# A change to a kernel

A Trainium2 kernel in raw Bass. Each change is traced through the code before it is run; then its result is given, and at the end why.

## The inputs

From the reference program:

~~~python
kernel_name = 'mk_flamingo_gated_d1_seqx_r4_98ec34'
~~~

The reference program's inputs, by name, type and shape:

~~~text
x: float32 [4, 512, 512]
ctx_512: float32 [4, 512, 128]
g_xattn: float32 [1]
g_ffn: float32 [1]
L0_xattn_Wq: float32 [128, 128]
L0_xattn_Wk: float32 [128, 128]
L0_xattn_gamma_raw: float32 []
L0_ffn_router_w: float32 [512, 8]
L0_ffn_gate_up_w: float32 [8, 512, 512]
L0_ffn_down_w: float32 [8, 256, 512]
L0_ffn_shared_gate_w: float32 [512, 256]
L0_ffn_shared_up_w: float32 [512, 256]
L0_ffn_shared_down_w: float32 [256, 512]
~~~

## The kernel

This version passes the check below. Parts that the changes do not touch are left out, as marked.

~~~python
from contextlib import ExitStack
import concourse.bass as bass
from concourse import mybir
F32 = mybir.dt.float32
F16 = mybir.dt.float16
BF16 = mybir.dt.bfloat16
I32 = mybir.dt.int32
U32 = mybir.dt.uint32
U8 = mybir.dt.uint8
I8 = mybir.dt.int8
ALU = mybir.AluOpType
ACT = mybir.ActivationFunctionType
AX_X = mybir.AxisListType.X
P = 128
EPS = 1e-5
TOP_K_RATIO = 0.3
HEADS = 4
BIG = 1e30
COUNTS = 5
Z_START = 0.52
def flamingo_gated_block(nc, x, ctx_in, g_xattn, g_ffn, wq, wk, gamma_raw, router_w, gate_up_w, down_w,
                         sh_gate_w, sh_up_w, sh_down_w, out):
    B, N, D = x.shape
    C = ctx_in.shape[2]
    E, _, F2 = gate_up_w.shape
    I = F2 // 2
    T = B * N
    RT = N // P
    GRP = P // RT
    DC = D // P
    IC = I // P
    CAP = T // P
    COLS = E * CAP
    MT = 2 * T // P + E - 1
    ROW = D + E
    SCALE = 1.0 / (float(C // HEADS) ** 0.5 * HEADS)
    KTH = max(1, int(N * TOP_K_RATIO))
    WIN = 8
    AIM = KTH - WIN / 2 - 0.5
    SHARE = (2, 1, 1, 1)
    DENS = N * 0.348
    SAMPLE = N // 2
    OWN = 2
    STRIDES = (1.1, 0.7, 0.6, 0.3)
    XG = 4
    assert C == P and N == D == 512 and COLS == P and F2 == 512 and RT == 4 and B == 4
    EARLY = -(-(2 * 2 * N - E * (P - 1)) // P)
    PLAN = ((0, EARLY), (EARLY, MT))
    assert EARLY == 9 and MT == 39
    PARTS = ((0, 0, 2), (0, 2, 4), (1, 0, 4), (2, 0, 4), (3, 0, 4))
    def part_of(b, i):
        return [n for n, (bb, lo, hi) in enumerate(PARTS) if b == bb and lo <= i < hi][0]
    JOBS = ([("S", n) for n in range(2 * RT)] + [("M", t) for t in range(4)]
            + [("S", n) for n in range(2 * RT, 3 * RT)] + [("M", t) for t in range(4, 7)]
            + [("S", n) for n in range(3 * RT, 4 * RT)] + [("M", t) for t in range(7, MT)])
    NJ = len(JOBS)
    def is_m(j):
        return JOBS[j][0] == "M"
    def m_count(j):
        return sum(1 for kind, _ in JOBS[:j] if kind == "M")
    def x_slot(j):
        kind, n = JOBS[j]
        return n % RT if kind == "S" else 2 + n % 2
    def job_of(kind, n):
        return JOBS.index((kind, n))
    def s_count_like(j):
        return sum(1 for k in range(j) if JOBS[k][0] == "S" and k % 2 == j % 2)
    def shared_before(j):
        last = [n for kind, n in JOBS[:j] if kind == "S"]
        return last[-1] if last and j - job_of("S", last[-1]) <= RT else None
# ... lines 71 to 73 left out
    x2_rows = nc.dram_tensor("x2_rows", (T + P, ROW), F32).ap()
    with ExitStack() as stack:
        def sb(name, shape, dt=F32):
            return stack.enter_context(nc.sbuf_tensor(name, shape, dt))
        def sem(name):
            return stack.enter_context(nc.semaphore(name))
        w_gu = sb("w_gu", [P, E * DC * F2])
        w_dn = sb("w_dn", [P, E * IC * D])
# ... lines 82 to 84 left out
        sim = sb("sim", [P, B, RT, N])
        tmp = sb("tmp", [P, RT, N])
        ge_words = sb("ge_words", [P, N])
        junk = sb("junk", [P, RT - min(SHARE), N], I8)
        xs = sb("xs", [P, 2, RT, D])
        x2 = sb("x2", [P, RT, D])
        xT = sb("xT", [P, RT, DC, P])
        xg = sb("xg", [P, XG, ROW])
        y_sb = sb("y_sb", [P, 2, D])
        silu = sb("silu", [P, I])
        h = sb("h", [P, I])
        hT = sb("hT", [P, 2, IC, P])
# ... lines 97 to 141 left out
        msumx = sb("msumx", [P, COLS], BF16)
        tab_f = sb("tab_f", [P, P])
        unused = sb("unused", [P, MT - EARLY])
        col_v = sb("col_v", [P, 4])
        el_b = sb("el_b", [P, 1], BF16)
        place = sb("place", [P, MT - EARLY])
        part_i = sb("part_i", [P, 3], I32)
        cols = sb("cols", [P, 8])
        part, r_of, e_of, thr_col, spare = cols[:, 0:1], cols[:, 1:2], cols[:, 2:3], cols[:, 3:5], cols[:, 5:6]
        idx = sb("idx", [P, MT], I32)
        etab = sb("etab", [1, MT], I32)
        oh_e = sb("oh_e", [P, MT, E], BF16)
        p_t = sb("p_t", [P, XG])
        p_junk = sb("p_junk", [P, XG, E])
        ident = sb("ident", [P, P])
        upper = sb("upper", [P, P], BF16)
        ones = sb("ones", [P, P], BF16)
        iota = sb("iota", [P, P])
        iota8 = iota[:, 0:E]
        iota_h = sb("iota_h", [P, P], F16)
        f_b = [stack.enter_context(nc.psum_tensor(f"front{n}", [P, 512], F32)) for n in range(2)]
        x_b = stack.enter_context(nc.psum_tensor("turned_x", [P, 512], F32))
        h_b = stack.enter_context(nc.psum_tensor("turned_h", [P, 512], F32))
        y_b = [stack.enter_context(nc.psum_tensor(f"down{n}", [P, 512], F32)) for n in range(2)]
        g_b = [stack.enter_context(nc.psum_tensor(f"gate_up{n}", [P, 512], F32)) for n in range(2)]
# ... lines 167 to 174 left out
        in_slot = tmp[:, 2, :].bitcast(F16).rearrange("p (n r) -> p n r", r=P)
        in_col = tmp[:, 3, :].bitcast(F16).rearrange("p (n c) -> p n c", c=COLS)
        zeros = xg[:, 0, :]
        ge = ge_words[:, :].bitcast(U8).rearrange("p (i n) -> p i n", i=RT)
        def sim_bank(n):
            if n < 2 * RT:
                return (f_b[0], f_b[1], y_b[0], y_b[1], g_b[0], g_b[1], f_b[0], f_b[1])[n]
            if n < 3 * RT:
                return (y_b[0], y_b[1], g_b[0], g_b[1])[n % RT]
            return x_b
        def rank_bank(b):
            return (x_b if b == 0 else f_b[0])[:, 0:RT * E]
# ... lines 187 to 192 left out
        exw_in = sem("exw_in")
# ... lines 194 to 229 left out
        at_ps = sem("at_ps")
# ... lines 231 to 238 left out
        x2t_ps = sem("x2t_ps")
# ... lines 240 to 257 left out
        place_ready = sem("place_ready")
        table_ps = sem("table_ps")
        table_used = sem("table_used")
        idx_ps = sem("idx_ps")
        plan_ready = sem("plan_ready")
        gu_ps = sem("gu_ps")
        silu_ready = sem("silu_ready")
        h_ready = sem("h_ready")
        ht_ps = sem("ht_ps")
        ht_done = sem("ht_done")
        y_ps = sem("y_ps")
        y_done = sem("y_done")
# ... lines 270 to 274 left out
        rows_out = [sem(f"rows_out_{b}") for b in range(B)]
        payload_out = [sem(f"payload_out_{b}") for b in range(B)]
        base_out = [sem(f"base_out_{b}") for b in range(B)]
# ... lines 278 to 286 left out
            def load_ctx(b):
                sp.dma_start(ctx_sb[:, b], ctx_v[b]).then_inc(ctx_loaded[b], 16)
# ... lines 289 to 374 left out
        def _(pool):
            steps = [0]
            G = nc.gpsimd
            def link(ins):
                steps[0] += 1
                ins.then_inc(pool_step, 1)
                pool.wait_ge(pool_step, steps[0])
# ... lines 382 to 397 left out
            def root_of_rows(b):
                pool.wait_ge(ln_in, b + 1)
                G.tensor_tensor(lnout[:, b % 2], lnin[:, b % 2], half[:, 1], ALU.pow).then_inc(ln_out, 1)
# ... lines 401 to 407 left out
            def shared(j):
                n = JOBS[j][1]
                pool.wait_ge(y_done, j + 1)
                pool.wait_ge(base_out[n // RT], 16)
                G.dma_start(out_v[n // RT][:, n % RT], y_sb[:, j % 2], accum_op=ALU.add).then_inc(shared_out[j % 2], 16)
            def gather(t):
                if t == 0:
                    pool.wait_ge(plan_ready, 1)
                    for b in range(2):
                        pool.wait_ge(rows_out[b], 16)
                        pool.wait_ge(payload_out[b], 16)
                    pool.wait_ge(dummy_out, 32)
                if t == EARLY:
                    pool.wait_ge(plan_ready, 2)
                    for b in range(2, B):
                        pool.wait_ge(rows_out[b], 16)
                        pool.wait_ge(payload_out[b], 16)
                if t >= XG:
                    pool.wait_ge(xt_ps, t - XG + 1)
                    pool.wait_ge(p_ready, t - XG + 1)
                G.indirect_dma_start(out=xg[:, t % XG, :], out_offset=None,
                                     in_=x2_rows[0:2 * N, :] if t < EARLY else x2_rows[:, :],
                                     in_offset=bass.IndirectOffsetOnAxis(ap=idx[:, t:t + 1], axis=0)
                                     ).then_inc(gathered[t % XG], 16)
            def scatter(t):
                j = job_of("M", t)
                pool.wait_ge(y_done, j + 1)
                if t == 0:
                    for m in range(2):
                        pool.wait_ge(shared_out[m], 16 * RT)
                else:
                    pool.wait_ge(scattered, 16 * t)
                if t == EARLY:
                    for m in range(2):
                        pool.wait_ge(shared_out[m], 16 * 2 * RT)
                G.indirect_dma_start(out=out[0:2 * N, :] if t < EARLY else out[:, :],
                                     out_offset=bass.IndirectOffsetOnAxis(ap=idx[:, t:t + 1], axis=0),
                                     in_=y_sb[:, j % 2, :], in_offset=None, compute_op=ALU.add
                                     ).then_inc(scattered, 16)
            root_of_rows(0)
# ... lines 448 to 490 left out
            shared(20)
            shared(21)
            shared(22)
            for t in range(7, MT - 6):
                if t + XG < MT:
                    gather(t + XG)
                scatter(t)
            gather(37)
            gather(38)
            scatter(33)
            scatter(34)
            scatter(35)
            scatter(36)
            scatter(37)
            scatter(38)
        @block.scalar
        def _(act):
            A = nc.scalar
            values, logits = [0], [0]
            def turned_ctx(b):
                act.wait_ge(ctxT_ps, b + 1)
                A.copy(ctxT[b], x_b[:, :]).then_inc(ctxT_ready, 1)
            def turned_q(b):
                act.wait_ge(qT_ps, b + 1)
                A.copy(qT[b], h_b[:, :]).then_inc(qT_ready, 1)
            def sim_of(b, i):
                n = RT * b + i
# ... lines 518 to 578 left out
            def silu_of(j):
                act.wait_ge(gu_ps, j + 1)
                if j:
                    act.wait_ge(h_ready, j)
                if is_m(j):
                    t = JOBS[j][1]
                    act.wait_ge(p_ready, t + 1)
                    A.activation(silu[:, :], g_b[j % 2][:, 0:I], ACT.Silu,
                                 scale=p_t[:, t % XG:t % XG + 1]).then_inc(silu_ready, 1)
                else:
                    A.activation(silu[:, :], g_b[j % 2][:, 0:I], ACT.Silu).then_inc(silu_ready, 1)
            def turned_h(j):
                act.wait_ge(ht_ps, m_count(j) + 1)
                if j >= 2:
                    act.wait_ge(y_ps, j - 1)
                A.copy(hT[:, j % 2], h_b[:, 0:I].rearrange("p (c t) -> p c t", c=IC)).then_inc(ht_done, 1)
            def turned_rows(t):
                j = job_of("M", t)
                act.wait_ge(xt_ps, t + 1)
                act.wait_ge(gu_ps, slot_uses_before(j))
                before = shared_before(j)
                if before is not None:
                    act.wait_ge(logitT_ps, before // RT + 1)
                A.copy(xT[:, x_slot(j)], x_b[:, :].rearrange("p (c t) -> p c t", c=DC)).then_inc(xt_done, 1)
            def y_of(j):
                act.wait_ge(y_ps, j + 1)
                if j >= 2:
                    if is_m(j - 2):
                        act.wait_ge(scattered, 16 * m_count(j - 1))
                    else:
                        act.wait_ge(shared_out[j % 2], 16 * s_count_like(j))
                A.activation(y_sb[:, j % 2], y_b[j % 2][:, :], ACT.Copy, scale=gates[:, 1:2]).then_inc(y_done, 1)
            act.dma_start(wqk[:, 0], wq).then_inc(wqk_in, 16)
            act.dma_start(wqk[:, 1], wk).then_inc(wqk_in, 16)
            act.wait_ge(scal_in, 48)
            A.activation(scal_t[0:1, 3:4], scal[0:1, 0:1], ACT.Silu)
            A.activation(scal_t[0:1, 0:2], scal[0:1, 0:2], ACT.Tanh)
            A.activation(scal_t[0:1, 2:3], scal[0:1, 2:3], ACT.Tanh, scale=0.5).then_inc(scal_ready, 1)
            act.wait_ge(gates_bc, 1)
            A.copy(gates[:, 0:3], g_b[1][:, 0:3]).then_inc(gates_ready, 1)
            turned_ctx(0)
            turned_q(0)
# ... lines 621 to 766 left out
            y_of(18)
            silu_of(20)
            turned_rows(7)
            turned_rows(8)
            silu_of(21)
            y_of(19)
            silu_of(22)
            silu_of(23)
            silu_of(24)
            turned_rows(9)
            y_of(20)
            y_of(21)
            turned_rows(10)
            turned_h(23)
            y_of(22)
            turned_h(24)
            silu_of(25)
            silu_of(26)
            y_of(23)
            turned_h(25)
            y_of(24)
            turned_rows(11)
            turned_h(26)
            y_of(25)
            for j in range(27, NJ - 6):
                silu_of(j)
                if j + 1 < NJ:
                    turned_rows(JOBS[j + 1][1])
                y_of(j - 1)
                turned_h(j)
            silu_of(49)
            turned_rows(34)
            y_of(48)
            turned_h(49)
            silu_of(50)
            turned_rows(35)
            y_of(49)
            turned_h(50)
            silu_of(51)
            turned_rows(36)
            y_of(50)
            turned_h(51)
            silu_of(52)
            turned_rows(37)
            y_of(51)
            turned_h(52)
            silu_of(53)
            y_of(52)
            turned_h(53)
            turned_rows(38)
            y_of(53)
            silu_of(54)
            turned_h(54)
            y_of(54)
        @block.tensor
        def _(pe):
            TE = nc.tensor
# ... lines 824 to 891 left out
            def table(b):
                pe.wait_ge(slot_oh, b + 1)
                for n in range(2 * RT):
                    mm = TE.matmul(f_b[0][:, 0:P], in_col[:, n], in_slot[:, n], start=(n == 0), stop=(n == 2 * RT - 1))
                mm.then_inc(table_ps, 1)
            def count_pairs(g):
                pe.wait_ge(msum_ready, g + 1)
                TE.matmul(f_b[1][:, 0:1], msumx[:, :], ones[:, 0:1], start=True, stop=True).then_inc(n_ps, 1)
            def order_columns(g):
                pe.wait_ge(elig_ready, g + 1)
                TE.matmul(f_b[1][:, 0:1], upper[:, :], el_b[:, :], start=True, stop=True).then_inc(pos_ps, 1)
            def name_rows(g):
                lo, hi = PLAN[g]
                pe.wait_ge(place_ready, g + 1)
                pe.wait_ge(table_used, 2 * g + 2)
                TE.matmul(f_b[1][:, 0:hi - lo], tab_f[:, :], place[:, 0:hi - lo], start=True, stop=True)
                TE.matmul(f_b[1][:, 64:64 + hi - lo], e_of.to_broadcast([P, P]), place[:, 0:hi - lo], start=True,
                          stop=True).then_inc(idx_ps, 1)
            experts = {}
            def load_expert(t):
                if t == 0:
                    pe.wait_ge(plan_ready, 1)
                if t == EARLY:
                    pe.wait_ge(plan_ready, 2)
                experts[t] = pe.value_load(etab[0:1, t:t + 1], min_val=0, max_val=E - 1)
            def turn_rows(t):
                load_expert(t)
                pe.wait_ge(gathered[t % XG], 16 * (t // XG + 1))
                if t:
                    pe.wait_ge(xt_done, t)
                for c in range(DC):
                    mm = TE.transpose(x_b[:, c * P:(c + 1) * P], xg[:, t % XG, c * P:(c + 1) * P], ident[:, :])
                mm.then_inc(xt_ps, 1)
            def up(j):
                kind, n = JOBS[j]
                if j >= 2:
                    pe.wait_ge(h_ready, j - 1)
                if kind == "S":
                    pe.wait_ge(x2t_done, n + 1)
                    if n == 0:
                        pe.wait_ge(shw_in, 48)
                else:
                    pe.wait_ge(xt_done, n + 1)
                    if n == 0:
                        pe.wait_ge(exw_in, 2 * 16 * E)
                if kind == "S":
                    for f in range(F2 // P):
                        for c in range(DC):
                            mm = TE.matmul(g_b[j % 2][:, f * P:(f + 1) * P], w_shgu[:, c, f * P:(f + 1) * P],
                                           xT[:, x_slot(j), c], start=(c == 0), stop=(c == DC - 1))
                else:
                    for c in range(DC):
                        mm = TE.matmul(g_b[j % 2][:, :], xT[:, x_slot(j), c],
                                       w_gu[:, bass.ds(experts[n] * (DC * F2) + c * F2, F2)], start=(c == 0),
                                       stop=(c == DC - 1))
                mm.then_inc(gu_ps, 1)
            def turn_h(j):
                pe.wait_ge(h_ready, j + 1)
                if m_count(j):
                    pe.wait_ge(ht_done, m_count(j))
                for c in range(IC):
                    mm = TE.transpose(h_b[:, c * P:(c + 1) * P], h[:, c * P:(c + 1) * P], ident[:, :])
                mm.then_inc(ht_ps, 1)
            def down(j):
                kind, n = JOBS[j]
                if kind == "S":
                    pe.wait_ge(h_ready, j + 1)
                else:
                    pe.wait_ge(ht_done, m_count(j) + 1)
                if j >= 2:
                    pe.wait_ge(y_done, j - 1)
                for c in range(IC):
                    if kind == "S":
                        w = w_shdn[:, c, :]
                    else:
                        w = w_dn[:, bass.ds(experts[n] * (IC * D) + c * D, D)]
                    mm = TE.matmul(y_b[j % 2][:, :], hT[:, j % 2, c], w, start=(c == 0), stop=(c == IC - 1))
                mm.then_inc(y_ps, 1)
            warm(0, 7)
            turn_ctx(0)
# ... lines 972 to 1163 left out
            order_columns(1)
            pe.wait_ge(rank_used, 4)
            table(3)
            turn_rows(7)
            name_rows(1)
            down(19)
            turn_rows(8)
            down(20)
            up(23)
            up(24)
            turn_rows(9)
            down(21)
            up(25)
            turn_h(23)
            turn_rows(10)
            down(22)
            up(26)
            turn_h(24)
            down(23)
            turn_h(25)
            down(24)
            turn_rows(11)
            turn_h(26)
            down(25)
            for j in range(27, NJ - 6):
                up(j)
                if j + 1 < NJ:
                    turn_rows(JOBS[j + 1][1])
                down(j - 1)
                turn_h(j)
            up(49)
            turn_rows(34)
            down(48)
            turn_h(49)
            up(50)
            turn_rows(35)
            down(49)
            turn_h(50)
            up(51)
            turn_rows(36)
            down(50)
            turn_h(51)
            up(52)
            turn_rows(37)
            down(51)
            turn_h(52)
            up(53)
            down(52)
            turn_h(53)
            turn_rows(38)
            down(53)
            up(54)
            turn_h(54)
            down(54)
        @block.vector
        def _(dve):
            steps = [0]
            tables = [0]
            V = nc.vector
            def link(ins):
                steps[0] += 1
                ins.then_inc(vector_step, 1)
                dve.wait_ge(vector_step, steps[0])
            def columns():
# ... lines 1228 to 1230 left out
                link(V.tensor_copy(r_of, part_i[:, 2:3]))
                V.tensor_copy(e_of, part_i[:, 1:2])
                V.tensor_scalar(thr_col[:, 0:1], r_of, float(P), float(P), ALU.mult, ALU.add)
                V.tensor_scalar(thr_col[:, 1:2], r_of, float(P), 1.0, ALU.mult, ALU.add)
                V.tensor_scalar(spare, part, float(T + 1), None, ALU.add)
            def row_stats(b):
                dve.wait_ge(x_in[b], 16)
                for i in range(RT):
                    ins = V.bn_stats(statx[:, i], xs[:, b % 2, i])
                link(ins)
                row_spread(b)
            def row_spread(b):
                for i in range(RT):
                    ins = V.bn_aggr(mvx[:, b % 2, i], statx[:, i])
                link(ins)
                V.tensor_scalar(lnin[:, b % 2], mvx[:, b % 2, :, 1], EPS, None, ALU.add).then_inc(ln_in, 1)
            def row_affine(b):
                dve.wait_ge(ln_out, b + 1)
# ... lines 1249 to 1445 left out
            def add_table(b):
                dve.wait_ge(table_ps, b + 1)
                ps = f_b[0][:, 0:P]
                if b == 0:
                    V.tensor_copy(tab_f[:, :], ps).then_inc(table_used, 1)
                else:
                    dve.wait_ge(table_used, b)
                    if b >= 2:
                        dve.wait_ge(idx_ps, 1)
                    V.tensor_tensor(tab_f[:, :], tab_f[:, :], ps, ALU.add).then_inc(table_used, 1)
            def sum_pairs(g):
                q = (2 * g + 1) % 2
                dve.wait_ge(mask_ready, 2 * g + 2)
                V.tensor_copy(msumx[:, :].rearrange("p (e r) -> p e r", e=E),
                              mpre[:, q, RT].unsqueeze(2).to_broadcast([P, E, CAP])).then_inc(msum_ready, 1)
            def choose_columns(g):
                dve.wait_ge(n_ps, g + 1)
                if g == 0:
                    link(V.tensor_scalar(col_v[:, 0:1], f_b[1][:, 0:1], thr_col[:, 0:1], None, ALU.is_ge))
                else:
                    link(V.scalar_tensor_tensor(col_v[:, 0:1], f_b[1][:, 0:1], thr_col[:, 1:2], col_v[:, 2:3],
                                                ALU.is_ge, ALU.mult))
                V.tensor_copy(el_b[:, :], col_v[:, 0:1]).then_inc(elig_ready, 1)
            def place_columns(g):
                lo, hi = PLAN[g]
                dve.wait_ge(pos_ps, g + 1)
                if g:
                    dve.wait_ge(idx_ps, g)
                link(V.tensor_copy(col_v[:, 1:2], f_b[1][:, 0:1]))
                V.tensor_scalar(place[:, 0:hi - lo], iota[:, 0:hi - lo], col_v[:, 1:2], col_v[:, 0:1],
                                ALU.is_equal, ALU.mult).then_inc(place_ready, 1)
                if g == 0:
                    link(V.scalar_tensor_tensor(col_v[:, 3:4], col_v[:, 1:2], float(hi - lo), col_v[:, 0:1],
                                                ALU.is_lt, ALU.mult))
                    link(V.tensor_scalar(col_v[:, 2:3], col_v[:, 3:4], -1.0, 1.0, ALU.mult, ALU.add))
            def read_plan(g):
                lo, hi = PLAN[g]
                dve.wait_ge(idx_ps, g + 1)
                link(V.tensor_scalar(unused[:, 0:hi - lo], f_b[1][:, 0:hi - lo], 0.0, spare, ALU.is_equal, ALU.mult))
                V.scalar_tensor_tensor(idx[:, lo:hi], f_b[1][:, 0:hi - lo], 1.0, unused[:, 0:hi - lo], ALU.subtract, ALU.add)
                V.tensor_copy(etab[:, lo:hi], f_b[1][0:1, 64:64 + hi - lo])
                V.tensor_tensor(oh_e[:, lo:hi], f_b[1][:, 64:64 + hi - lo].unsqueeze(2).to_broadcast([P, hi - lo, E]),
                                iota8.unsqueeze(1).to_broadcast([P, hi - lo, E]), ALU.is_equal).then_inc(plan_ready, 1)
                dve.wait_ge(plan_ready, g + 1)
            def weight_of(t):
                r = t % XG
                dve.wait_ge(gathered[r], 16 * (t // XG + 1))
                if t >= XG:
                    dve.wait_ge(h_ready, job_of("M", t - XG) + 1)
                V.scalar_tensor_tensor(p_junk[:, r], xg[:, r, D:ROW], 1.0, oh_e[:, t],
                                       ALU.mult, ALU.mult, accum_out=p_t[:, r:r + 1]).then_inc(p_ready, 1)
            def gate(j):
                dve.wait_ge(silu_ready, j + 1)
                if is_m(j):
                    t = JOBS[j][1]
                    dve.wait_ge(p_ready, t + 1)
                    if t:
                        dve.wait_ge(ht_ps, t)
                    V.scalar_tensor_tensor(h[:, :], g_b[j % 2][:, I:F2], p_t[:, t % XG:t % XG + 1], silu[:, :],
                                           ALU.mult, ALU.mult).then_inc(h_ready, 1)
                else:
                    if j >= 2:
                        dve.wait_ge(y_ps, j - 1)
                    V.tensor_tensor(hT[:, j % 2].rearrange("p c t -> p (c t)"), g_b[j % 2][:, I:F2], silu[:, :],
                                    ALU.mult).then_inc(h_ready, 1)
# ... lines 1511 to 1683 left out
            gate(20)
            choose_columns(1)
            place_columns(1)
            add_table(3)
            read_plan(1)
            gate(21)
            gate(22)
            gate(23)
            weight_of(9)
            weight_of(10)
            gate(24)
            for j in range(25, NJ - 6):
                gate(j)
                t = JOBS[j][1]
                if t + 2 < MT:
                    weight_of(t + 2)
            gate(49)
            weight_of(35)
            weight_of(36)
            gate(50)
            weight_of(37)
            weight_of(38)
            gate(51)
            gate(52)
            gate(53)
            gate(54)
_INS = ["x", "ctx_512", "g_xattn", "g_ffn", "L0_xattn_Wq", "L0_xattn_Wk", "L0_xattn_gamma_raw", "L0_ffn_router_w",
        "L0_ffn_gate_up_w", "L0_ffn_down_w", "L0_ffn_shared_gate_w", "L0_ffn_shared_up_w", "L0_ffn_shared_down_w"]
def kernel(**inputs):
    import numpy as _np
    import concourse.bacc as _bacc
    from concourse import mybir as _mybir
    from concourse.bass_utils import run_bass_kernel_spmd as _run
    nc = _bacc.Bacc("TRN2", target_bir_lowering=False, num_devices=1)
    arrays, args = {}, []
    for name in _INS:
        a = _np.ascontiguousarray(inputs[name])
        if a.size == 1:
            a = a.reshape(1, 1)
        arrays[f"in_{name}_dram"] = a
        args.append(nc.dram_tensor(f"in_{name}_dram", a.shape, _mybir.dt.from_np(a.dtype), kind="ExternalInput").ap())
    b, n, d = inputs["x"].shape
    out = nc.dram_tensor("out_dram", (b * n + 128, d), _mybir.dt.from_np(_np.dtype("float32")), kind="ExternalOutput").ap()
    flamingo_gated_block(nc, *args, out)
    r = _run(nc, [arrays], core_ids=[0])
    return r.results[0]["out_dram"][:b * n].reshape(b, n, d)
~~~

## The check

Each version is built for the chip and then run in the instruction-level simulator with its race detector on. The run must end, and the outputs must be finite and agree with the reference within bounds. A version can fail by a data race, a semaphore race, a deadlock, NaN or inf, wrong values, a read of memory that it has not written, or a refusal by the build. The simulator fills memory that was never written with NaN and refuses most reads of bytes that still belong to an earlier tile.

## Change 1, to the kernel above

~~~diff
--- before.py
+++ after.py
@@ -31,7 +31,9 @@
     IC = I // P
     CAP = T // P
     COLS = E * CAP
-    MT = 2 * T // P + E - 1
+    UNIT = P // 4
+    MIX = 9
+    MT = 34
     ROW = D + E
     SCALE = 1.0 / (float(C // HEADS) ** 0.5 * HEADS)
     KTH = max(1, int(N * TOP_K_RATIO))
@@ -45,8 +47,14 @@
     XG = 4
     assert C == P and N == D == 512 and COLS == P and F2 == 512 and RT == 4 and B == 4
     EARLY = -(-(2 * 2 * N - E * (P - 1)) // P)
-    PLAN = ((0, EARLY), (EARLY, MT))
-    assert EARLY == 9 and MT == 39
+    FULL = -(-(2 * T - E * (P - 1)) // P)
+    PLAN = ((0, EARLY), (EARLY, FULL))
+    UNITS = 4 * MIX
+    assert EARLY == 9 and FULL == 25 and MT == FULL + MIX
+    assert (2 * T - E) // UNIT + E - 4 * FULL <= UNITS
+    MIXED = (10, 13, 16, 19, 22, 25, 28, 31, 33)
+    def column_of(t):
+        return FULL + MIXED.index(t) if t in MIXED else t - sum(1 for m in MIXED if m < t)
     PARTS = ((0, 0, 2), (0, 2, 4), (1, 0, 4), (2, 0, 4), (3, 0, 4))
     def part_of(b, i):
         return [n for n, (bb, lo, hi) in enumerate(PARTS) if b == bb and lo <= i < hi][0]
@@ -54,6 +62,8 @@
             + [("S", n) for n in range(2 * RT, 3 * RT)] + [("M", t) for t in range(4, 7)]
             + [("S", n) for n in range(3 * RT, 4 * RT)] + [("M", t) for t in range(7, MT)])
     NJ = len(JOBS)
+    def mixed_at(j):
+        return MIXED.index(JOBS[j][1]) if JOBS[j][0] == "M" and JOBS[j][1] in MIXED else None
     def is_m(j):
         return JOBS[j][0] == "M"
     def m_count(j):
@@ -142,14 +152,15 @@
         msumx = sb("msumx", [P, COLS], BF16)
         tab_f = sb("tab_f", [P, P])
         unused = sb("unused", [P, MT - EARLY])
-        col_v = sb("col_v", [P, 4])
+        col_v = sb("col_v", [P, 9])
         el_b = sb("el_b", [P, 1], BF16)
-        place = sb("place", [P, MT - EARLY])
+        place = sb("place", [P, FULL - EARLY])
         part_i = sb("part_i", [P, 3], I32)
-        cols = sb("cols", [P, 8])
-        part, r_of, e_of, thr_col, spare = cols[:, 0:1], cols[:, 1:2], cols[:, 2:3], cols[:, 3:5], cols[:, 5:6]
+        cols = sb("cols", [P, 10])
+        part, r_of, e_of, thr_col, spare = cols[:, 0:1], cols[:, 1:2], cols[:, 2:3], cols[:, 3:4], cols[:, 4:5]
+        dump, thr_u = cols[:, 5:6], cols[:, 6:10]
         idx = sb("idx", [P, MT], I32)
-        etab = sb("etab", [1, MT], I32)
+        etab = sb("etab", [1, FULL], I32)
         oh_e = sb("oh_e", [P, MT, E], BF16)
         p_t = sb("p_t", [P, XG])
         p_junk = sb("p_junk", [P, XG, E])
@@ -175,6 +186,19 @@
         in_slot = tmp[:, 2, :].bitcast(F16).rearrange("p (n r) -> p n r", r=P)
         in_col = tmp[:, 3, :].bitcast(F16).rearrange("p (n c) -> p n c", c=COLS)
         zeros = xg[:, 0, :]
+        tmp_flat = tmp[:, :, :].rearrange("p i n -> p (i n)")
+        place_q = tmp[:, 1, 0:4 * UNITS].rearrange("p (q u) -> p q u", q=4)
+        place_u = tmp[:, 1, 4 * UNITS:5 * UNITS]
+        after_u = tmp[:, 1, 5 * UNITS:6 * UNITS]
+        own4 = tmp[:, 1, 6 * UNITS:6 * UNITS + 4]
+        first4 = tmp[:, 1, 6 * UNITS + 4:6 * UNITS + 8]
+        row_f = tmp[:, 3, 0:MIX]
+        twin = tmp[:, 3, 16:16 + MIX]
+        idx_s = tmp[:, 3, 32:32 + MIX].bitcast(I32)
+        etab_u = tmp[0:1, 3, 64:64 + UNITS].bitcast(I32)
+        unit_gu = sim[:, :, :, :].rearrange("p b i n -> p b (i n)")
+        unit_dn = xs[:, :, :, :].rearrange("p q (a c) d -> p (q a) (c d)", c=2)
+        fold_m = x2[:, :, :].rearrange("p i d -> p (i d)")
         ge = ge_words[:, :].bitcast(U8).rearrange("p (i n) -> p i n", i=RT)
         def sim_bank(n):
             if n < 2 * RT:
@@ -260,6 +284,15 @@
         table_used = sem("table_used")
         idx_ps = sem("idx_ps")
         plan_ready = sem("plan_ready")
+        share_ready = sem("share_ready")
+        unit_ps = sem("unit_ps")
+        twin_ps = sem("twin_ps")
+        twins_done = sem("twins_done")
+        scatter_ready = sem("scatter_ready")
+        gu_staged = sem("gu_staged")
+        dn_staged = sem("dn_staged")
+        fold_ps = sem("fold_ps")
+        folded = sem("folded")
         gu_ps = sem("gu_ps")
         silu_ready = sem("silu_ready")
         h_ready = sem("h_ready")
@@ -427,11 +460,16 @@
                     pool.wait_ge(p_ready, t - XG + 1)
                 G.indirect_dma_start(out=xg[:, t % XG, :], out_offset=None,
                                      in_=x2_rows[0:2 * N, :] if t < EARLY else x2_rows[:, :],
-                                     in_offset=bass.IndirectOffsetOnAxis(ap=idx[:, t:t + 1], axis=0)
+                                     in_offset=bass.IndirectOffsetOnAxis(ap=idx[:, column_of(t):column_of(t) + 1], axis=0)
                                      ).then_inc(gathered[t % XG], 16)
             def scatter(t):
                 j = job_of("M", t)
                 pool.wait_ge(y_done, j + 1)
+                m = mixed_at(j)
+                rows = idx[:, column_of(t):column_of(t) + 1] if m is None else idx_s[:, m:m + 1]
+                if m is not None:
+                    pool.wait_ge(folded, m + 1)
+                    pool.wait_ge(scatter_ready, 1)
                 if t == 0:
                     for m in range(2):
                         pool.wait_ge(shared_out[m], 16 * RT)
@@ -441,7 +479,7 @@
                     for m in range(2):
                         pool.wait_ge(shared_out[m], 16 * 2 * RT)
                 G.indirect_dma_start(out=out[0:2 * N, :] if t < EARLY else out[:, :],
-                                     out_offset=bass.IndirectOffsetOnAxis(ap=idx[:, t:t + 1], axis=0),
+                                     out_offset=bass.IndirectOffsetOnAxis(ap=rows, axis=0),
                                      in_=y_sb[:, j % 2, :], in_offset=None, compute_op=ALU.add
                                      ).then_inc(scattered, 16)
             root_of_rows(0)
@@ -491,18 +529,10 @@
             shared(20)
             shared(21)
             shared(22)
-            for t in range(7, MT - 6):
+            for t in range(7, MT):
                 if t + XG < MT:
                     gather(t + XG)
                 scatter(t)
-            gather(37)
-            gather(38)
-            scatter(33)
-            scatter(34)
-            scatter(35)
-            scatter(36)
-            scatter(37)
-            scatter(38)
         @block.scalar
         def _(act):
             A = nc.scalar
@@ -608,6 +638,19 @@
                     else:
                         act.wait_ge(shared_out[j % 2], 16 * s_count_like(j))
                 A.activation(y_sb[:, j % 2], y_b[j % 2][:, :], ACT.Copy, scale=gates[:, 1:2]).then_inc(y_done, 1)
+            def stage_down(m, g):
+                if m == 0 and g == 0:
+                    act.wait_ge(plan_ready, 2)
+                    act.wait_ge(exw_in, 2 * 16 * E)
+                    act.wait_ge(base_out[2], 16)
+                    act.wait_ge(base_out[3], 16)
+                if m and g == 0:
+                    act.wait_ge(y_ps, job_of("M", MIXED[m - 1]) + 1)
+                e = act.value_load(etab_u[0:1, 4 * m + g:4 * m + g + 1], min_val=0, max_val=E - 1)
+                A.copy(unit_dn[:, g], w_dn[:, bass.ds(e * (IC * D), IC * D)]).then_inc(dn_staged, 1)
+            def folded_y(j):
+                act.wait_ge(fold_ps, mixed_at(j) + 1)
+                A.copy(y_sb[:, j % 2], f_b[0][:, :]).then_inc(folded, 1)
             act.dma_start(wqk[:, 0], wq).then_inc(wqk_in, 16)
             act.dma_start(wqk[:, 1], wk).then_inc(wqk_in, 16)
             act.wait_ge(scal_in, 48)
@@ -767,57 +810,42 @@
             y_of(18)
             silu_of(20)
             turned_rows(7)
-            turned_rows(8)
             silu_of(21)
             y_of(19)
             silu_of(22)
+            turned_rows(8)
+            y_of(20)
             silu_of(23)
+            turned_h(23)
             silu_of(24)
+            y_of(21)
             turned_rows(9)
-            y_of(20)
-            y_of(21)
-            turned_rows(10)
-            turned_h(23)
+            stage_down(0, 0)
             y_of(22)
             turned_h(24)
+            stage_down(0, 1)
             silu_of(25)
-            silu_of(26)
+            turned_rows(10)
             y_of(23)
+            y_of(24)
             turned_h(25)
-            y_of(24)
-            turned_rows(11)
-            turned_h(26)
-            y_of(25)
-            for j in range(27, NJ - 6):
+            stage_down(0, 2)
+            stage_down(0, 3)
+            for j in range(26, NJ):
                 silu_of(j)
                 if j + 1 < NJ:
                     turned_rows(JOBS[j + 1][1])
+                if mixed_at(j - 2) is not None:
+                    folded_y(j - 2)
                 y_of(j - 1)
                 turned_h(j)
-            silu_of(49)
-            turned_rows(34)
-            y_of(48)
-            turned_h(49)
-            silu_of(50)
-            turned_rows(35)
-            y_of(49)
-            turned_h(50)
-            silu_of(51)
-            turned_rows(36)
-            y_of(50)
-            turned_h(51)
-            silu_of(52)
-            turned_rows(37)
-            y_of(51)
-            turned_h(52)
-            silu_of(53)
-            y_of(52)
-            turned_h(53)
-            turned_rows(38)
-            y_of(53)
-            silu_of(54)
-            turned_h(54)
-            y_of(54)
+                for k in (1, 2):
+                    m = mixed_at(j - k)
+                    if m is not None and m + 1 < MIX:
+                        for g in (2 * k - 2, 2 * k - 1):
+                            stage_down(m + 1, g)
+            y_of(NJ - 1)
+            folded_y(NJ - 1)
         @block.tensor
         def _(pe):
             TE = nc.tensor
@@ -900,22 +928,54 @@
             def order_columns(g):
                 pe.wait_ge(elig_ready, g + 1)
                 TE.matmul(f_b[1][:, 0:1], upper[:, :], el_b[:, :], start=True, stop=True).then_inc(pos_ps, 1)
+            def order_units():
+                pe.wait_ge(share_ready, 1)
+                TE.matmul(f_b[1][:, 1:2], upper[:, :], el_b[:, :], start=True, stop=True).then_inc(unit_ps, 1)
             def name_rows(g):
                 lo, hi = PLAN[g]
                 pe.wait_ge(place_ready, g + 1)
                 pe.wait_ge(table_used, 2 * g + 2)
                 TE.matmul(f_b[1][:, 0:hi - lo], tab_f[:, :], place[:, 0:hi - lo], start=True, stop=True)
-                TE.matmul(f_b[1][:, 64:64 + hi - lo], e_of.to_broadcast([P, P]), place[:, 0:hi - lo], start=True,
-                          stop=True).then_inc(idx_ps, 1)
+                mm = TE.matmul(f_b[1][:, 64:64 + hi - lo], e_of.to_broadcast([P, P]), place[:, 0:hi - lo], start=True,
+                               stop=True)
+                if g == 1:
+                    by_group = place_q.rearrange("p q (s g) -> p q g s", g=4)
+                    all_group = place_u.rearrange("p (s g) -> p g s", g=4)
+                    for r in range(4):
+                        at = slice(r * UNIT, (r + 1) * UNIT)
+                        for q in range(4):
+                            TE.matmul(f_b[1][at, hi - lo:MT - lo], tab_f[:, q * UNIT:(q + 1) * UNIT], by_group[:, q, r],
+                                      start=(q == 0), stop=(q == 3))
+                        TE.matmul(f_b[1][at, 64 + hi - lo:64 + MT - lo], e_of.to_broadcast([P, UNIT]), all_group[:, r],
+                                  start=True, stop=True)
+                    mm = TE.matmul(f_b[1][0:1, 128:128 + UNITS], e_of, place_u, start=True, stop=True)
+                mm.then_inc(idx_ps, 1)
+            def twin_rows(k):
+                pe.wait_ge(plan_ready, 2)
+                if k == 2:
+                    pe.wait_ge(twins_done, 1)
+                for m in range(4 * k, min(4 * k + 4, MIX)):
+                    mm = TE.matmul(f_b[k % 2][:, (m % 4) * P:(m % 4 + 1) * P], row_f[:, m:m + 1].to_broadcast([P, P]),
+                                   ident[:, :], start=True, stop=True)
+                mm.then_inc(twin_ps, 1)
+            def fold(j):
+                m = mixed_at(j)
+                pe.wait_ge(y_done, j + 1)
+                pe.wait_ge(twins_done, 3)
+                if m:
+                    pe.wait_ge(folded, m)
+                TE.matmul(f_b[0][:, :], fold_m[:, m * P:(m + 1) * P], y_sb[:, j % 2], start=True,
+                          stop=True).then_inc(fold_ps, 1)
             experts = {}
             def load_expert(t):
                 if t == 0:
                     pe.wait_ge(plan_ready, 1)
                 if t == EARLY:
                     pe.wait_ge(plan_ready, 2)
-                experts[t] = pe.value_load(etab[0:1, t:t + 1], min_val=0, max_val=E - 1)
+                experts[t] = pe.value_load(etab[0:1, column_of(t):column_of(t) + 1], min_val=0, max_val=E - 1)
             def turn_rows(t):
-                load_expert(t)
+                if t not in MIXED:
+                    load_expert(t)
                 pe.wait_ge(gathered[t % XG], 16 * (t // XG + 1))
                 if t:
                     pe.wait_ge(xt_done, t)
@@ -939,6 +999,13 @@
                         for c in range(DC):
                             mm = TE.matmul(g_b[j % 2][:, f * P:(f + 1) * P], w_shgu[:, c, f * P:(f + 1) * P],
                                            xT[:, x_slot(j), c], start=(c == 0), stop=(c == DC - 1))
+                elif mixed_at(j) is not None:
+                    pe.wait_ge(gu_staged, 4 * mixed_at(j) + 4)
+                    for c in range(DC):
+                        for r in range(4):
+                            at = slice(r * UNIT, (r + 1) * UNIT)
+                            mm = TE.matmul(g_b[j % 2][at, :], xT[:, x_slot(j), c, at], unit_gu[:, r, c * F2:(c + 1) * F2],
+                                           start=(c == 0), stop=(c == DC - 1))
                 else:
                     for c in range(DC):
                         mm = TE.matmul(g_b[j % 2][:, :], xT[:, x_slot(j), c],
@@ -960,6 +1027,15 @@
                     pe.wait_ge(ht_done, m_count(j) + 1)
                 if j >= 2:
                     pe.wait_ge(y_done, j - 1)
+                if mixed_at(j) is not None:
+                    pe.wait_ge(dn_staged, 4 * mixed_at(j) + 4)
+                    for c in range(IC):
+                        for r in range(4):
+                            at = slice(r * UNIT, (r + 1) * UNIT)
+                            mm = TE.matmul(y_b[j % 2][at, :], hT[:, j % 2, c, at], unit_dn[:, r, c * D:(c + 1) * D],
+                                           start=(c == 0), stop=(c == IC - 1))
+                    mm.then_inc(y_ps, 1)
+                    return
                 for c in range(IC):
                     if kind == "S":
                         w = w_shdn[:, c, :]
@@ -1164,57 +1240,37 @@
             order_columns(1)
             pe.wait_ge(rank_used, 4)
             table(3)
+            down(19)
             turn_rows(7)
+            order_units()
+            turn_rows(8)
             name_rows(1)
-            down(19)
-            turn_rows(8)
             down(20)
             up(23)
+            twin_rows(0)
             up(24)
+            turn_h(23)
+            down(21)
             turn_rows(9)
-            down(21)
+            twin_rows(1)
+            down(22)
+            turn_h(24)
             up(25)
-            turn_h(23)
             turn_rows(10)
-            down(22)
-            up(26)
-            turn_h(24)
             down(23)
+            twin_rows(2)
+            down(24)
             turn_h(25)
-            down(24)
-            turn_rows(11)
-            turn_h(26)
-            down(25)
-            for j in range(27, NJ - 6):
+            for j in range(26, NJ):
                 up(j)
+                if mixed_at(j - 2) is not None:
+                    fold(j - 2)
                 if j + 1 < NJ:
                     turn_rows(JOBS[j + 1][1])
                 down(j - 1)
                 turn_h(j)
-            up(49)
-            turn_rows(34)
-            down(48)
-            turn_h(49)
-            up(50)
-            turn_rows(35)
-            down(49)
-            turn_h(50)
-            up(51)
-            turn_rows(36)
-            down(50)
-            turn_h(51)
-            up(52)
-            turn_rows(37)
-            down(51)
-            turn_h(52)
-            up(53)
-            down(52)
-            turn_h(53)
-            turn_rows(38)
-            down(53)
-            up(54)
-            turn_h(54)
-            down(54)
+            down(NJ - 1)
+            fold(NJ - 1)
         @block.vector
         def _(dve):
             steps = [0]
@@ -1231,8 +1287,10 @@
                 link(V.tensor_copy(r_of, part_i[:, 2:3]))
                 V.tensor_copy(e_of, part_i[:, 1:2])
                 V.tensor_scalar(thr_col[:, 0:1], r_of, float(P), float(P), ALU.mult, ALU.add)
-                V.tensor_scalar(thr_col[:, 1:2], r_of, float(P), 1.0, ALU.mult, ALU.add)
                 V.tensor_scalar(spare, part, float(T + 1), None, ALU.add)
+                V.tensor_scalar(dump, part, float(T), None, ALU.add)
+                for q in range(4):
+                    V.tensor_scalar(thr_u[:, q:q + 1], r_of, float(P), float(q * UNIT + 1), ALU.mult, ALU.add)
             def row_stats(b):
                 dve.wait_ge(x_in[b], 16)
                 for i in range(RT):
@@ -1461,10 +1519,11 @@
             def choose_columns(g):
                 dve.wait_ge(n_ps, g + 1)
                 if g == 0:
-                    link(V.tensor_scalar(col_v[:, 0:1], f_b[1][:, 0:1], thr_col[:, 0:1], None, ALU.is_ge))
+                    link(V.tensor_scalar(col_v[:, 0:1], f_b[1][:, 0:1], thr_col, None, ALU.is_ge))
                 else:
-                    link(V.scalar_tensor_tensor(col_v[:, 0:1], f_b[1][:, 0:1], thr_col[:, 1:2], col_v[:, 2:3],
-                                                ALU.is_ge, ALU.mult))
+                    link(V.tensor_copy(col_v[:, 4:5], f_b[1][:, 0:1]))
+                    V.tensor_scalar(own4, thr_u, col_v[:, 4:5], col_v[:, 2:3], ALU.is_le, ALU.mult)
+                    link(V.scalar_tensor_tensor(col_v[:, 0:1], col_v[:, 4:5], thr_col, col_v[:, 2:3], ALU.is_ge, ALU.mult))
                 V.tensor_copy(el_b[:, :], col_v[:, 0:1]).then_inc(elig_ready, 1)
             def place_columns(g):
                 lo, hi = PLAN[g]
@@ -1472,27 +1531,74 @@
                 if g:
                     dve.wait_ge(idx_ps, g)
                 link(V.tensor_copy(col_v[:, 1:2], f_b[1][:, 0:1]))
-                V.tensor_scalar(place[:, 0:hi - lo], iota[:, 0:hi - lo], col_v[:, 1:2], col_v[:, 0:1],
-                                ALU.is_equal, ALU.mult).then_inc(place_ready, 1)
+                ins = V.tensor_scalar(place[:, 0:hi - lo], iota[:, 0:hi - lo], col_v[:, 1:2], col_v[:, 0:1],
+                                      ALU.is_equal, ALU.mult)
                 if g == 0:
-                    link(V.scalar_tensor_tensor(col_v[:, 3:4], col_v[:, 1:2], float(hi - lo), col_v[:, 0:1],
-                                                ALU.is_lt, ALU.mult))
+                    ins.then_inc(place_ready, 1)
+                link(V.scalar_tensor_tensor(col_v[:, 3:4], col_v[:, 1:2], float(hi - lo), col_v[:, 0:1],
+                                            ALU.is_lt, ALU.mult))
+                if g == 0:
                     link(V.tensor_scalar(col_v[:, 2:3], col_v[:, 3:4], -1.0, 1.0, ALU.mult, ALU.add))
+                else:
+                    link(V.tensor_scalar(col_v[:, 5:6], col_v[:, 3:4], -1.0, 1.0, ALU.mult, ALU.add))
+                    link(V.tensor_scalar(own4, own4, col_v[:, 5:6], None, ALU.mult))
+                    link(V.tensor_reduce(col_v[:, 6:7], own4, AX_X, ALU.add))
+                    V.tensor_copy(el_b[:, :], col_v[:, 6:7]).then_inc(share_ready, 1)
+            def place_units():
+                dve.wait_ge(unit_ps, 1)
+                link(V.tensor_copy(col_v[:, 7:8], f_b[1][:, 1:2]))
+                V.tensor_scalar(first4, iota[:, 0:4], col_v[:, 7:8], None, ALU.add)
+                V.tensor_scalar(after_u, iota[:, 0:UNITS], col_v[:, 7:8], None, ALU.is_ge)
+                link(V.tensor_tensor(col_v[:, 8:9], col_v[:, 7:8], col_v[:, 6:7], ALU.add))
+                for q in range(4):
+                    V.tensor_scalar(place_q[:, q], iota[:, 0:UNITS], first4[:, q:q + 1], own4[:, q:q + 1],
+                                    ALU.is_equal, ALU.mult)
+                V.scalar_tensor_tensor(place_u, iota[:, 0:UNITS], col_v[:, 8:9], after_u, ALU.is_lt,
+                                       ALU.mult).then_inc(place_ready, 1)
             def read_plan(g):
                 lo, hi = PLAN[g]
+                to = hi if g == 0 else MT
                 dve.wait_ge(idx_ps, g + 1)
-                link(V.tensor_scalar(unused[:, 0:hi - lo], f_b[1][:, 0:hi - lo], 0.0, spare, ALU.is_equal, ALU.mult))
-                V.scalar_tensor_tensor(idx[:, lo:hi], f_b[1][:, 0:hi - lo], 1.0, unused[:, 0:hi - lo], ALU.subtract, ALU.add)
+                link(V.tensor_scalar(unused[:, 0:to - lo], f_b[1][:, 0:to - lo], 0.0, spare, ALU.is_equal, ALU.mult))
+                V.scalar_tensor_tensor(idx[:, lo:to], f_b[1][:, 0:to - lo], 1.0, unused[:, 0:to - lo], ALU.subtract, ALU.add)
                 V.tensor_copy(etab[:, lo:hi], f_b[1][0:1, 64:64 + hi - lo])
-                V.tensor_tensor(oh_e[:, lo:hi], f_b[1][:, 64:64 + hi - lo].unsqueeze(2).to_broadcast([P, hi - lo, E]),
-                                iota8.unsqueeze(1).to_broadcast([P, hi - lo, E]), ALU.is_equal).then_inc(plan_ready, 1)
+                if g == 1:
+                    V.scalar_tensor_tensor(row_f, f_b[1][:, hi - lo:to - lo], 1.0, unused[:, hi - lo:to - lo],
+                                           ALU.subtract, ALU.add)
+                    V.tensor_copy(etab_u, f_b[1][0:1, 128:128 + UNITS])
+                V.tensor_tensor(oh_e[:, lo:to], f_b[1][:, 64:64 + to - lo].unsqueeze(2).to_broadcast([P, to - lo, E]),
+                                iota8.unsqueeze(1).to_broadcast([P, to - lo, E]), ALU.is_equal).then_inc(plan_ready, 1)
                 dve.wait_ge(plan_ready, g + 1)
+            def find_twins(k):
+                dve.wait_ge(twin_ps, k + 1)
+                if k == 0:
+                    dve.wait_ge(rows_out[B - 1], 16)
+                    dve.wait_ge(x2t_ps, RT * B)
+                for m in range(4 * k, min(4 * k + 4, MIX)):
+                    others = f_b[k % 2][:, (m % 4) * P:(m % 4 + 1) * P]
+                    V.tensor_scalar(fold_m[:, m * P:(m + 1) * P], others, row_f[:, m:m + 1], None, ALU.is_equal)
+                    ins = V.scalar_tensor_tensor(tmp_flat[:, m * P:(m + 1) * P], others, row_f[:, m:m + 1], upper[:, :],
+                                                 ALU.is_equal, ALU.mult, accum_out=twin[:, m:m + 1])
+                ins.then_inc(twins_done, 1)
+            def scatter_rows():
+                dve.wait_ge(twins_done, 3)
+                link(V.tensor_scalar(unused[:, 0:MIX], row_f, dump, None, ALU.subtract))
+                link(V.tensor_tensor(unused[:, 0:MIX], unused[:, 0:MIX], twin[:, :], ALU.mult))
+                V.tensor_tensor(idx_s, row_f, unused[:, 0:MIX], ALU.subtract).then_inc(scatter_ready, 1)
+            def stage_up(m, g):
+                if m == 0 and g == 0:
+                    dve.wait_ge(exw_in, 2 * 16 * E)
+                    dve.wait_ge(at_ps, RT * B)
+                if m and g == 0:
+                    dve.wait_ge(gu_ps, job_of("M", MIXED[m - 1]) + 1)
+                e = dve.value_load(etab_u[0:1, 4 * m + g:4 * m + g + 1], min_val=0, max_val=E - 1)
+                V.tensor_copy(unit_gu[:, g], w_gu[:, bass.ds(e * (DC * F2), DC * F2)]).then_inc(gu_staged, 1)
             def weight_of(t):
                 r = t % XG
                 dve.wait_ge(gathered[r], 16 * (t // XG + 1))
                 if t >= XG:
                     dve.wait_ge(h_ready, job_of("M", t - XG) + 1)
-                V.scalar_tensor_tensor(p_junk[:, r], xg[:, r, D:ROW], 1.0, oh_e[:, t],
+                V.scalar_tensor_tensor(p_junk[:, r], xg[:, r, D:ROW], 1.0, oh_e[:, column_of(t)],
                                        ALU.mult, ALU.mult, accum_out=p_t[:, r:r + 1]).then_inc(p_ready, 1)
             def gate(j):
                 dve.wait_ge(silu_ready, j + 1)
@@ -1685,28 +1791,34 @@
             choose_columns(1)
             place_columns(1)
             add_table(3)
+            gate(21)
+            place_units()
             read_plan(1)
-            gate(21)
             gate(22)
+            stage_up(0, 0)
             gate(23)
             weight_of(9)
+            stage_up(0, 1)
+            find_twins(0)
+            gate(24)
+            stage_up(0, 2)
             weight_of(10)
-            gate(24)
-            for j in range(25, NJ - 6):
+            find_twins(1)
+            stage_up(0, 3)
+            gate(25)
+            find_twins(2)
+            weight_of(11)
+            scatter_rows()
+            for j in range(26, NJ):
                 gate(j)
                 t = JOBS[j][1]
                 if t + 2 < MT:
                     weight_of(t + 2)
-            gate(49)
-            weight_of(35)
-            weight_of(36)
-            gate(50)
-            weight_of(37)
-            weight_of(38)
-            gate(51)
-            gate(52)
-            gate(53)
-            gate(54)
+                for k in (0, 1):
+                    m = mixed_at(j - k)
+                    if m is not None and m + 1 < MIX:
+                        for g in (2 * k, 2 * k + 1):
+                            stage_up(m + 1, g)
 _INS = ["x", "ctx_512", "g_xattn", "g_ffn", "L0_xattn_Wq", "L0_xattn_Wk", "L0_xattn_gamma_raw", "L0_ffn_router_w",
         "L0_ffn_gate_up_w", "L0_ffn_down_w", "L0_ffn_shared_gate_w", "L0_ffn_shared_up_w", "L0_ffn_shared_down_w"]
 def kernel(**inputs):
~~~

### Trace

1. Hunks in order.
- Constants: MT 39→34, UNIT 32, MIX 9, FULL 25, UNITS 36; MIXED tiles and `column_of`, `mixed_at`.
- Small tiles: `col_v` 9 columns, `place` 16, `cols` 10, `etab` 25; `thr_col` shrinks to one column; `dump` and `thr_u` are new.
- Overlays: `place_q`, `place_u`, `after_u`, `own4`, `first4` in tmp[:,1]; `row_f`, `twin`, `idx_s`, `etab_u` in tmp[:,3]; `unit_gu` on sim, `unit_dn` on xs, `fold_m` on x2, `tmp_flat` as junk.
- Nine semaphores.
- Pool: index columns, the mixed scatter's waits, one loop to MT.
- Scalar: `stage_down`, `folded_y`, new order.
- Tensor: `order_units`, longer `name_rows`, `twin_rows`, `fold`, mixed `up` and `down`, new order.
- Vector: unit planning, `find_twins`, `scatter_rows`, `stage_up`, new order.

2. Job arithmetic. 16 S jobs lie before M7, so job(t)=t+16 for t>=7 and NJ=50. Mixed jobs are 26, 29, 32, 35, 38, 41, 44, 47 and 49. `column_of`: 9→9, 10→25, 11→10, 32→24, 33→33. `etab` has 25 columns and only unmixed tiles index it, at most 24. E=8: FULL=ceil((4096-1016)/128)=25, and units are at most 127+8-100=35 <= 36. The asserts hold.

3. Do the planning values name each row once? `own4` is `thr_u <= count`, times remaining, later times not-placed. Full columns are at least 9 after two batches (`EARLY`) and at least 25 in all, so both full-plan ranges fill. `el_b` then carries the share, 0..4, exact in BF16. `upper` gives the exclusive start; `place_q` marks u = start+q, and `place_u` marks start <= u < start+share. In `name_rows`, unit u=4s+g lands on partitions 32g..32g+31 of column 16+s, which matches `etab_u[4*m+g]`. Values are consistent.

4. Is all PSUM read in `read_plan(1)` written? Columns 0:16 come from the full matmul, 16:25 from four quadrant groups, 64:80 and 80:89 likewise, 128:164 on partition 0 only, which is all `etab_u` reads. `start=(q == 0)` in one quadrant clears only that bank × quadrant, as the Trainium skill's PSUM page has it. Every element is written.

5. Mixed `up` interleaves four groups: for each c, r=0..3 with `start=(c == 0)`. Does r=1's start destroy r=0's sum? The outputs are 32 partitions each at 0, 32, 64, 96, so the quadrants differ; the PSUM page calls such groups independent. Start partition 96 is allowed by the TensorE page for a 32-wide output. K is 128, and operands start at partition 0. Rhs width 512 is one bank. `down` has the same form. No fault here.

6. PSUM ownership. `order_units` writes f_b[1] column 1 after `share_ready`, which follows DVE's copy of column 0. `name_rows(1)` waits `place_ready` 2: g=0 gives 1, `place_columns(1)` none, `place_units` the second, after its read of column 1. `twin_rows` waits `plan_ready` 2; k=2 reuses f_b[0] and waits `twins_done` 1. `fold` waits `twins_done` 3 and `folded` m. No engine pair is left unordered on f_b.

7. tmp overlays. Is in_col still read when `row_f` overwrites tmp[:,3]? `table(3)` precedes `name_rows(1)` on the PE, and `read_plan(1)` waits `idx_ps` 2, so that closes. Junk of `find_twins` covers elements 0..1151, ending in tmp[:,2,0:128]; tmp[:,3] starts at 1536, so `row_f` is safe, and place_q was consumed before `idx_ps` 2. Earlier readers of tmp[:,1], and aliases in lines 167 to 174, are left out and not guessed at.

8. sim, xs, x2. `unit_gu` is [P,4,2048], equal to DC*F2; `unit_dn` is [P,4,1024], equal to IC*D. First writes wait `at_ps` 16, `base_out[2]` and `base_out[3]`, and for x2 `rows_out[3]` and `x2t_ps` 16. The code that raises them is partly left out (store_base, for one), so their counts stay unseen. Later restages wait `gu_ps` and `y_ps` of the previous mixed job, so WAR with PE closes.

9. Moved order, PE after `table(3)`: `down(19)` needs `h_ready` 20 and `y_done` 18, both earlier. `turn_rows(7)`, then `order_units` (`share_ready` from `place_columns(1)`, before `add_table(3)`), `turn_rows(8)` needing `xt_done` 8, which ACT gives in `turned_rows(7)` before `y_of(19)`. DVE's `gate(21)` needs silu(21) (ACT, after `turned_rows(7)`) and `y_ps` 20 from `down(19)`, now earlier. So `place_units` and `name_rows(1)` proceed without `y_of(19)`. `gather(8)` lay ahead of `shared(19)` on Pool already, since the old ACT did `turned_rows(8)` before `y_of(19)`.

10. Next stretch: `turned_h(23)` waits `y_ps` 22 from `down(21)`, which PE reaches after `turn_h(23)`, needing `y_done` 20 = `y_of(19)`. `up(24)` needs `gate(22)`; `turn_rows(9)` needs `xt_done` 9. `turn_h(24)` needs `gate(24)`, which waits `find_twins(0)` from `twin_rows(0)`, earlier. `up(25)` needs `turned_rows(9)`, ahead of `stage_down(0, 0)`. `turn_h(25)` needs `gate(25)`, behind `find_twins(1)` from `twin_rows(1)`; `find_twins(2)` follows. No cycle appears.

11. Loop, j=26: `up(26)` waits `gu_staged` 4, all four before `gate(25)`. `down(26)` in j=27 waits `dn_staged` 4. j=28: `fold(26)` needs `y_done` 27 from ACT's j=27; ACT then does `folded_y(26)`; Pool's `scatter(10)` waits `folded` 1. `y_of(28)` waits scattered 16*11, so y_sb[0] is safe. Middle, j=31: `gather(17)` precedes `scatter(13)`, so `weight_of(17)` runs; `gather(18)` is needed only at j=32. `folded_y(29)` is reached before `y_of(30)`.

12. End: the gap 47→49 is two. `stage_up(8, 0..1)` at j=47, 2..3 at j=48, before `up(49)` waits 36. `stage_down(8, 2..3)` falls at j=49 after `turned_h(49)`, before `down(49)` needs 36. `y_of(49)` needs `scatter(31)`, which waits `folded` 8, given in the same iteration before `y_of(48)`. `fold(49)` and `folded_y(49)` close. Pool's last `scatter(33)` waits `folded` 9.

13. Does a mixed tile repeat a row in one scatter-add? The DMA page says a repeated index loses an addend. A token has two experts, so a row appears at most twice; `fold_m` sums both copies into both partitions, and `twin`=1 turns one of them into T+p. Idle rows already have T+p, so indices stay unique. y is finite on idle rows (weight from the dummy rows), so the 0/1 matmul does not spread NaN, given the zeros store, which is left out.

14. Semaphore and operand check. `scatter` computes `rows` before `for m in range(2)` reuses m. `idx_s` and `etab_u` are I32 views written by converting ops and read after `scatter_ready` and `plan_ready` 2. DVE read-after-write pairs go through `link` or a semaphore: `unused`, `own4`, `col_v`, `first4` all do. f_b[0] as single PSUM tensor input is legal; `upper` is SBUF.

15. Weighing: no printed line breaks order, value or bounds. The riskiest access is `stage_up(0, 0)` writing over sim, closed by `dve.wait_ge(at_ps, RT * B)`, with the unseen overlays in tmp[:,1] next. The forecast is a pass.

Verdict before the run: it passes the check (chance of passing: 75 in 100).

### Result

The version passed the check.

## Why change 1 passed

A near version deadlocked:

~~~text
DeadlockException: Deadlock detected!
simulate(): machine quiescent with 6 timeline(s) still parked — deadlock:
  Core 0: DVE waits for PE, PE waits for DVE.
  The program has branches, so an instruction said to be still to come may never run.
  Core 0: DVE is stuck at I-6400 (TensorTensor, kernel.py:1615): y_ps (Sem196) is 19 and must be >= 20. PE I-3384 (Matmult, kernel.py:1044) would add 1, but comes 26 instructions after I-3357, where PE is stuck; 30 more instructions would add to it.
[cut]
~~~

From that version to this one:

~~~diff
--- before.py
+++ after.py
@@ -1241,9 +1241,9 @@
             pe.wait_ge(rank_used, 4)
             table(3)
+            down(19)
             turn_rows(7)
             order_units()
+            turn_rows(8)
             name_rows(1)
-            down(19)
-            turn_rows(8)
             down(20)
             up(23)
@@ -1791,9 +1791,9 @@
             choose_columns(1)
             place_columns(1)
+            add_table(3)
             gate(21)
-            add_table(3)
             place_units()
+            read_plan(1)
             gate(22)
-            read_plan(1)
             stage_up(0, 0)
             gate(23)
~~~

The tightest spot is the PE order around `name_rows(1)`. It waits for `place_ready` 2, raised in `place_units()`, and `table_used` 4, raised in `add_table(3)`. `gate(21)` is a shared job and waits for `y_ps` 20, which the last matmul of `down(19)` raises.

The near version put `gate(21)` ahead of `add_table(3)` and `place_units()` on DVE, and `down(19)` behind `name_rows(1)` on PE. Each in-order stream then needed the other's later work. Its message fits: DVE stands at a TensorTensor with `y_ps` 19 against 20, and the increment lies 26 instructions beyond where PE is stuck. The message cuts off before naming PE's wait; by the code it is one of the two in `name_rows(1)`, whose 23 matmuls and the 2 of `down(19)` nearly fill that distance: `place_columns(1)`, which DVE has passed, had raised `share_ready` for `order_units()`, and the waits of `turn_rows(7)` lie more than 26 instructions back.

In the passing version `down(19)` stands right after `table(3)` and needs only `h_ready` 20 and `y_done` 18, so `gate(21)` is released. `add_table(3)` also moved ahead of `gate(21)`. By the printed waits the `down(19)` move alone breaks this cycle; the other moves were not run separately. The rule, that one engine's stream cannot get past an unmet wait, comes from the code and the message.

On a chip. No chip run of this version is shown, and a pass in the simulator leaves that open.

The trace in hindsight. The forecast was right. Step 9 decided it: `gate(21)` needs "`y_ps` 20 from `down(19)`, now earlier", so `place_units` and `name_rows(1)` go ahead. The near version's message shows that very value missing. Recounted: 16 shared plus 7 routed jobs before M7 make job 23, `FULL` 25, 35 units against 36, and `gu_staged` 36 for the last mixed tile. Step 15 named the overlay on `sim` as riskiest, whereas the run of the near version points to step 9's order. Steps 7, 8 and 13 rested partly on left-out lines: earlier users of `tmp`, the counts behind `at_ps` and `base_out`, and the zero store. The pass settles those doubts for the simulator only.

To carry over. When planning work is interleaved with a job pipeline on two in-order engines, list for each moved block its waits and the block that raises each, and check that neither engine puts a raiser behind a wait that depends on the other's later block.
